# A change to a kernel

A Trainium2 kernel in raw Bass for eight cores. Each change is traced through the code before it is run; then its result is given, and at the end why.

## The inputs

From the reference program:

~~~python
kernel_name = 'mk_macaron_d1_jaxref_1024_a3c2a1'
def setup_inputs(seed: int = 0):
    np.random.seed(seed)
    _w = jnp.asarray
    def _L0_attn_setup():
        import jax, jax.numpy as jnp
        import numpy as np
        import math
        N_HEADS, D_HEAD, D_MODEL = (16, 64, 1024)
        B, S = (4, 2048)
        NEG_MASK = -100000.0
        key = jax.random.key(seed)
        ks = jax.random.split(key, 9)
        bound = math.sqrt(6.0 / (D_MODEL + D_HEAD))
        def w(k):
            return jax.random.uniform(k, (N_HEADS, D_MODEL, D_HEAD), jnp.float32, -bound, bound)
        return {'x': jax.random.normal(ks[0], (B, S, D_MODEL), jnp.float32), 'Q_w': w(ks[1]), 'Q_b': jnp.zeros((N_HEADS, D_HEAD), jnp.float32), 'K_w': w(ks[2]), 'K_b': jnp.zeros((N_HEADS, D_HEAD), jnp.float32), 'V_w': w(ks[3]), 'V_b': jnp.zeros((N_HEADS, D_HEAD), jnp.float32), 'O_w': jax.random.uniform(ks[4], (N_HEADS, D_HEAD, D_MODEL), jnp.float32, -bound, bound), 'O_b': jnp.zeros((D_MODEL,), jnp.float32)}
    _L0_attn_in = _L0_attn_setup()
    def _L0_ffn_setup():
        import jax, jax.numpy as jnp
        import numpy as np
        D_MODEL, D_FF, RANK = (1024, 4096, 256)
        B, S = (4, 4096)
        key = jax.random.key(seed)
        ks = jax.random.split(key, 7)
        return {'x': jax.random.normal(ks[0], (B, S, D_MODEL), dtype=jnp.float32), 'U1': jax.random.normal(ks[1], (D_MODEL, RANK), dtype=jnp.float32) * 0.02, 'V1': jax.random.normal(ks[2], (RANK, D_FF), dtype=jnp.float32) * 0.02, 'b1': jnp.zeros((D_FF,), dtype=jnp.float32), 'U2': jax.random.normal(ks[3], (D_FF, RANK), dtype=jnp.float32) * 0.02, 'V2': jax.random.normal(ks[4], (RANK, D_MODEL), dtype=jnp.float32) * 0.02, 'b2': jnp.zeros((D_MODEL,), dtype=jnp.float32)}
    _L0_ffn_in = _L0_ffn_setup()
    _d = {
        "L0_attn_x": _L0_attn_in["x"],
        "L0_attn_Q_w": _L0_attn_in["Q_w"],
        "L0_attn_Q_b": _L0_attn_in["Q_b"],
        "L0_attn_K_w": _L0_attn_in["K_w"],
        "L0_attn_K_b": _L0_attn_in["K_b"],
        "L0_attn_V_w": _L0_attn_in["V_w"],
        "L0_attn_V_b": _L0_attn_in["V_b"],
        "L0_attn_O_w": _L0_attn_in["O_w"],
        "L0_attn_O_b": _L0_attn_in["O_b"],
        "L0_ffn_U1": _L0_ffn_in["U1"],
        "L0_ffn_V1": _L0_ffn_in["V1"],
        "L0_ffn_b1": _L0_ffn_in["b1"],
        "L0_ffn_U2": _L0_ffn_in["U2"],
        "L0_ffn_V2": _L0_ffn_in["V2"],
        "L0_ffn_b2": _L0_ffn_in["b2"],
    }
    _x0 = _d["L0_attn_x"]
    _d["L0_attn_x"] = jax.random.normal(jax.random.fold_in(jax.random.key(seed), 1), (8, 2048, 1024), dtype=_x0.dtype)
    del _x0
    return _d
~~~

## The kernel

This version passes the check below. Parts that the changes do not touch are left out, as marked.

~~~python
import itertools
import numpy as np
import ml_dtypes
import concourse.bass as bass
import concourse.mybir as mybir
from concourse.bass_utils import run_bass_kernel_spmd
F32 = mybir.dt.float32
BF16 = mybir.dt.bfloat16
AF = mybir.ActivationFunctionType
OP = mybir.AluOpType
AX = mybir.AxisListType
S = 2048
D = 1024
NM = D // 128
NP = 8
# ... lines 16 to 18 left out
TC = 512
NCH = S // TC
EPS = 1e-5
KB = 1024
C_B1, C_B2, C_QB, C_KB, C_OB, NCOL = 0, 32, 40, 48, 56, 64
class Queue:
# ... lines 25 to 28 left out
        self.items = []
        self.passed = {}
    def need(self, *tokens):
        for t in tokens:
            if t is None:
                continue
            if isinstance(t, list):
                self.need(*t)
                continue
            sem, val = t
            if self.passed.get(id(sem), 0) >= val:
                continue
            self.passed[id(sem)] = val
            self.items.append(lambda e, sem=sem, val=val: e.wait_ge(sem, val))
    def do(self, fn):
        self.n += 1
        self.items.append(lambda e, fn=fn: fn(e).then_inc(self.sem, 1))
        return (self.sem, self.n)
    def run(self, fn):
        self.items.append(fn)
# ... lines 49 to 53 left out
class Landing:
    def __init__(self, nc, name):
        self.sem = nc.alloc_semaphore("d_" + name)
        self.n = 0
    def load(self, q, out, src):
        self.n += 16
        q.items.append(lambda e, out=out, src=src: e.dma_start(out, src).then_inc(self.sem, 16))
        return (self.sem, self.n)
def build_nc(debug=()):
# ... lines 63 to 70 left out
    d_wq = dram("wq", [NP, 128, NM, 128])
    d_wk = dram("wk", [NP, 128, NM, 128])
    d_wv = dram("wv", [NP, 128, NM, 128])
# ... lines 74 to 77 left out
    d_cf = dram("cf", [128, 2, 128])
# ... lines 79 to 84 left out
    s_mu = dram("smu", [NCH, TC], F32, "Internal")
    dbg = {n: dram("dbg_" + n, [NCH, 128, NM, TC], kind="ExternalOutput") for n in debug}
    PE, ACT, DVE, POOL, SP = (Queue(nc, n) for n in ("pe", "act", "dve", "pool", "sp"))
# ... lines 88 to 93 left out
    def at(name, shape, dt, off):
        return nc.alloc_sbuf_tensor_at(name, [128] + shape, dt, offset=off)
    R_X, R_YB, R_AT = region(64 * KB), region(32 * KB), region(32 * KB)
    R_V, R_QK, R_PT, R_W = region(24 * KB), region(24 * KB), region(8 * KB), region(16 * KB)
    R_SQ, R_RS, R_VAR = region(8 * KB), region(4 * KB), region(4 * KB)
    R_C = region(5 * KB)
    x = at("x", [NCH, NM, TC], F32, R_X)
    yb = at("yb", [NCH, NM, TC], BF16, R_YB)
    attn = at("attn", [NCH, NP, TC], BF16, R_AT)
    sq = at("sq", [NM, TC], BF16, R_SQ)
    rstd = at("rstd", [2, TC], F32, R_RS)
    var = at("var", [2, TC], F32, R_VAR)
    cbf = at("cb", [4, 128], BF16, R_C)
    sel = at("cfs", [2, 128], F32, R_C + KB)
# ... lines 108 to 113 stand in the diff
    mask = cbf[:, 2:4, :]
    epsc = small[:, 0:1]
    b2h = small[:, 1:9]
    nmax = small[:, 9:17]
    ucol = small[:, 17:21]
    nbias = small[:, 21:25]
# ... lines 120 to 125 stand in the diff
    t_cb = ld_cb.load(SP, cbf[:, :, :], d_cb)
    ld_x = [[Landing(nc, f"x{c}{i}") for i in range(4)] for c in range(NCH)]
    t_x = [[None] * 4 for _ in range(NCH)]
    def load_x(c, i):
        t_x[c][i] = ld_x[c][i].load(SP, x[:, c, 2 * i:2 * i + 2, :], d_x[c, :, 2 * i:2 * i + 2, :])
    t_eps = POOL.do(lambda e: e.memset(epsc, EPS))
    def ln_cast(c, i, xb, x_ready, free=None, q=DVE):
        q.need(x_ready, free)
        return q.do(lambda e: e.tensor_copy(xb[:, 2 * i:2 * i + 2, :], x[:, c, 2 * i:2 * i + 2, :]))
    def ln_square(q, i, src, ready, free, buf):
        o, a = buf[:, 2 * i:2 * i + 2, :], src[:, 2 * i:2 * i + 2, :]
        q.need(ready, free)
        if q is ACT:
            return q.do(lambda e: e.activation(o, a, AF.Square))
        return q.do(lambda e: e.tensor_tensor(o, a, a, OP.mult))
    def ln_sum(b, tiles, ready):
        PE.need(bank_free[b])
        t = None
        for m in range(NM):
            PE.need(ready[m // 2])
            f = lambda e, m=m: e.matmul(ps[:, b, :], ones, tiles[:, m, :], start=(m == 0), stop=(m == NM - 1))
            if m < NM - 1:
                PE.run(f)
            else:
                t = PE.do(f)
        return t
# ... lines 152 to 155 left out
        bank_free[b1] = ACT.do(lambda e: e.activation(rstd[:, slot, :], ps[:, b1, :], AF.Square))
# ... lines 157 to 159 left out
        bank_free[b2] = DVE.do(lambda e: e.tensor_tensor(var[:, slot, :], ps[:, b2, :], rstd[:, slot, :], OP.subtract))
# ... lines 161 to 180 left out
        bank_free[b] = t
# ... lines 182 to 192 left out
        bank_free[b] = None
# ... lines 194 to 223 left out
    def ffn_v2(F, c, m, b):
# ... lines 225 to 229 left out
        if m == NM - 1:
            F["qm_free"][c % 2] = t
        DVE.need(t, F["t_b2"], F["t_xin"][c, m])
        t = DVE.do(lambda e: e.scalar_tensor_tensor(
            x[:, c, m, :], ps[:, b, :], F["b2"][:, m:m + 1], x[:, c, m, :], OP.add, OP.add))
        bank_free[b] = t
        return t
    def new_ffn(**kw):
        F = dict(t_pb={}, t_gelu={}, t_u2={}, t_qm={}, pb_free=[None, None], qm_free=[None, None],
                 rstd0_free=None, t_xin={})
# ... lines 240 to 246 stand in the diff
    stg = at("stg", [NST, 1024], F32, R_V)
# ... lines 248 to 256 stand in the diff
    def stage(src):
        i = st_n[0] % NST
        st_n[0] += 1
        SP.need(st_free[i])
        return i, ld_st[i].load(SP, stg[:, i, :], src)
    u1_st = [stage(d_u1[i].rearrange("p c r -> p (c r)")) for i in range(2)]
    for i in range(4):
        load_x(0, i)
    t_cols = ld_cols.load(SP, cols[:, :], d_cols)
    t_of = ld_of.load(SP, onef[:, :], d_of)
    F1 = new_ffn(b2=b2c, u1=u1b, v1=v1b, u2=u2b, v2=v2b, hb=hb, pb=pb, qm=qm, t_v1=[None] * 8, t_u2w=[None] * 8)
# ... lines 268 to 271 left out
    def cast_v1u2(j):
        i, t = w_in["v1", j]
        DVE.need(t)
        st_free[i] = F1["t_v1"][j] = DVE.do(lambda e, i=i: e.tensor_copy(
            v1b[:, j].rearrange("p a f -> p (a f)"), stg[:, i, :]))
        i, t = w_in["u2", j]
        POOL.need(t)
        st_free[i] = F1["t_u2w"][j] = POOL.do(lambda e, i=i: e.tensor_copy(
            u2b[:, 4 * j:4 * j + 4, :].rearrange("p c r -> p (c r)"), stg[:, i, :]))
# ... lines 281 to 283 left out
    def center_v2():
        F1["t_v2"], F1["t_v2r"] = [], []
        for r in range(2):
            i, t_ld = w_in["v2", r]
            POOL.need(t_ld)
            F1["t_v2r"].append(POOL.do(lambda e, i=i, r=r: e.tensor_copy(v2r[:, r, :], stg[:, i, :])))
            DVE.need(t_ld)
# ... lines 291 to 297 stand in the diff
            st_free[i] = [t, F1["t_v2r"][r]]
            t = DVE.do(lambda e, r=r: e.tensor_copy(rmb[:, r, :], rmc[:, r:r + 1].broadcast_to([128, 128])))
            F1["t_v2"].append(t)
    def center_b2():
        DVE.need(t_b2h)
        t = DVE.do(lambda e: e.tensor_reduce(small[:, 37:38], b2h, AX.X, OP.add))
        PE.need(t, t_of, bank_free[6])
        t = PE.do(lambda e: e.matmul(ps[:, 6, 0:1], onef[:, :], small[:, 37:38], start=True, stop=True))
        DVE.need(t)
        t = DVE.do(lambda e: e.tensor_copy(mb2, ps[:, 6, 0:1]))
        bank_free[6] = t
# ... lines 309 to 313 left out
        u1_cast.append(DVE.do(lambda e, i=i: e.tensor_copy(
            u1b[:, 4 * i:4 * i + 4, :].rearrange("p c r -> p (c r)"), stg[:, u1_st[i][0], :])))
# ... lines 316 to 334 left out
        st_free[u1_st[i][0]] = t
    bank_free[0] = t
# ... lines 337 to 349 left out
    for i in range(4):
        t1 = pair_mm(5, lambda k: ones, xb0, i, cast0[i])
        if i == 3:
            t2 = pair_mm(6, lambda k: ones, sq, i, sq0[i])
        for m in range(2):
            tk[m] = pair_mm((7, 3)[m], lambda k, m=m: u1b[:, k, 128 * m:128 * (m + 1)], xb0, i, F1["t_u1"])
        if i < 3:
            pair_mm(6, lambda k: ones, sq, i, sq0[i])
    sq_free = t2
    t_r = ln_rstd(0, 1, ln_var(0, 5, t1, 6, t2, None))
# ... lines 360 to 367 stand in the diff
    ACT.do(lambda e: e.activation(small[:, 25:26], epsc, AF.Gelu_apprx_tanh))
    for j in range(3):
        load_v1u2(j)
    cast_v1u2(0)
    u1_evict(F1, 0, (7, 3), tk, t_r)
    load_v1u2(3)
    for i in range(2):
        load_x(1, i)
    DVE.need(t_cols)
    t_b2h = DVE.do(lambda e: e.tensor_scalar(b2h, cols[:, C_B2:C_B2 + 8], 0.5, None, OP.mult))
    t_yb = [None] * NCH
    sq1 = at("sq1", [NM, TC], BF16, R_W + 8 * KB)
    def ln1_prep(c, i):
        t = ln_cast(c, i, yb[:, c], t_x[c][i])
        L.setdefault(("c", c), []).append(t)
        L.setdefault(("s", c), []).append(ln_square(DVE, i, yb[:, c], t, L.get("sq1f"), sq1))
    def ln1_stat(c, b1, b2):
        a = ln_sum(b1, yb[:, c], L["c", c])
        b = ln_sum(b2, sq1, L["s", c])
        L["sq1f"] = b
        L["v", c] = ln_var(0, b1, a, b2, b, F1["rstd0_free"])
        keep_mean(c, b1, a)
# ... lines 390 to 396 stand in the diff
        t = PE.do(lambda e: e.matmul(ps[:, b, :], rmb[:, 1, :], qm[:, c % 2, 1, :], start=False, stop=True))
# ... lines 398 to 423 stand in the diff
        t = ln_rstd(lo, hi, [L.get(("v", c + 1)), L.get(("v2", c - 1))])
        if c >= 1:
            L["r2", c - 1] = t
        if c + 1 < NCH:
            tk = u1_chunk(F1, c + 1, banks, yb[:, c + 1], None)
            L["u1", c + 1] = tk
            u1_evict(F1, c + 1, banks, tk, t)
    L["u1", 0] = tk
    extra = {}
    def put(c, s, fn, *args):
        extra.setdefault(NF * c + s, []).append(lambda: fn(*args))
# ... lines 435 to 483 left out
    ld_sc = [Landing(nc, f"sc{i}") for i in range(4)]
    t_sc = []
    def keep_weights():
        SP.need(F1["t_v1"], F1["t_u2w"], F1["t_u1"], F1["t_v2r"])
        t_sc.extend([ld_sc[0].load(SP, s_v1, v1b[:, :, :, :]), ld_sc[1].load(SP, s_u2, u2b[:, :, :]),
                     ld_sc[2].load(SP, s_u1, u1b[:, :, :]), ld_sc[3].load(SP, s_v2, v2r[:, :, :])])
    put(1, 9, keep_weights)
    V = [at(f"V{i}", [16, 2, 192], BF16, R_V + 12 * KB * i) for i in range(2)]
    QZ = [at(f"QZ{i}", [2, S], BF16, R_QK + 12 * KB * i) for i in range(2)]
    KM = [at(f"KM{i}", [S], BF16, R_QK + 12 * KB * i + 8 * KB) for i in range(2)]
    pt = at("pt", [4, 2, TC], BF16, R_PT)
    wqk = at("wqk", [2, NM, 128], BF16, R_W)
# ... lines 496 to 502 stand in the diff
    t_w = {}
    wq_free = [None, None]
    wv_free = [None]
    vslot_free = [None, None]
    t_V = {}
    t_QK = {}
# ... lines 509 to 514 stand in the diff
    def soon(ns, fn):
        agenda.append((now[0] + ns, fn))
    def run_due(upto=None):
        t = now[0] if upto is None else upto
        for a in [a for a in agenda if a[0] <= t]:
            agenda.remove(a)
            a[1]()
    def main_bank():
        ab_n[0] += 1
        return 6 + ab_n[0] % 2
    def side_bank():
        return 6 + (ab_n[0] + 1) % 2
    def w_load(i, src, free=None):
        SP.need(w_stage_free[i], free)
        return ld_w[i].load(SP, wst[:, i], src)
    def w_cast(i, t_ld, dst, free):
# ... lines 531 to 539 stand in the diff
            f = lambda e, k=k: e.matmul(ps[:, b, :], wqk[:, which, k, :], yb[:, ch, k, :],
                                        start=(k == 0), stop=(k == NM - 1))
            if k < NM - 1:
                PE.run(f)
                yield 1
            else:
# ... lines 546 to 557 stand in the diff
                r = slice(64 * h, 64 * h + 64)
                toks.append(DVE.do(lambda e, r=r, h=h: e.tensor_scalar(
                    QZ[s][r, h, csl], ps[r, b, :], cols[r, C_QB + p:C_QB + p + 1], None, OP.add)))
        elif q is ACT:
            toks.append(ACT.do(lambda e: e.activation(
                KM[s][:, csl], ps[:, b, :], AF.Identity, bias=cols[:, C_KB + p:C_KB + p + 1])))
        else:
            toks.append(DVE.do(lambda e: e.tensor_scalar(
# ... lines 566 to 573 stand in the diff
                    tn = DVE.do(lambda e, r=r, h=h: e.tensor_tensor(
                        nsq[r, n, :], QZ[s][r, h, csl], QZ[s][r, h, csl], OP.mult))
            else:
                tn = DVE.do(lambda e: e.tensor_tensor(nsq[:, n, :], KM[s][:, csl], KM[s][:, csl], OP.mult))
            L["n", p, which, ch] = (n, tn)
        if p == 0:
            squares()
# ... lines 581 to 593 stand in the diff
        bank_free[b] = t
        L["m", p] = t
        yield 1
    def bound(p):
        DVE.need(L["m", p])
        t = DVE.do(lambda e: e.tensor_reduce(ucol[:, 0:2], nmax.rearrange("p (a b) -> p a b", a=2), AX.X, OP.max))
        DVE.need(t)
        t = DVE.do(lambda e: e.scalar_tensor_tensor(ucol[:, 2:3], ucol[:, 0:1], 1e-12, ucol[:, 1:2],
                                                    OP.max, OP.mult))
        DVE.need(t)
        t = DVE.do(lambda e: e.tensor_scalar(ucol[:, 2:3], ucol[:, 2:3], 1e-30, None, OP.max))
        L["b", p] = t
    def bound_root(p):
        ACT.need(L["b", p])
        t = ACT.do(lambda e: e.activation(ucol[:, 3:4], ucol[:, 2:3], AF.Ln))
        ACT.need(t)
        L["u", p] = ACT.do(lambda e: e.activation(ucol[:, 3:4], ucol[:, 3:4], AF.Exp, scale=0.5))
    def bound_out(p):
        b = side_bank()
        PE.need(L["u", p], bank_free[b], t_cf)
        for h in range(2):
            f = lambda e, h=h: e.matmul(ps[:, b, h:h + 1], sel[:, h, :], ucol[:, 3:4], start=True, stop=True)
            if h == 0:
                PE.run(f)
            else:
                t = PE.do(f)
        DVE.need(t, L.get(("qkend", p - 2)))
        t = DVE.do(lambda e: e.tensor_copy(nbias[:, 2 * (p % 2):2 * (p % 2) + 2], ps[:, b, 0:2]))
# ... lines 622 to 629 stand in the diff
            for k in range(NM):
                f = lambda e, k=k, kt=kt, o=o: e.matmul(
                    ps[:, b, o:o + 256], yb[:, kt // 4, k, 128 * (kt % 4):128 * (kt % 4 + 1)],
                    wvb[:, k, :], start=(k == 0), stop=(k == NM - 1))
                if k < NM - 1:
                    PE.run(f)
                    if k % 2:
                        yield 1
                else:
                    t = PE.do(f)
                    if kt == kt0:
                        yield 1
        DVE.need(t, vslot_free[gr % 2], t_vb[0])
        dst = V[gr % 2][:, kt0:kt0 + 2, :, :].rearrange("p t a (h d) -> p (t a) h d", h=3)[:, :, 0:3:2, :]
        td = DVE.do(lambda e: e.tensor_tensor(
            dst, ps[:, b, :].rearrange("p (a h d) -> p a h d", a=4, h=2),
            vbr[:, :].rearrange("p (a h d) -> p a h d", a=4, h=2), OP.add))
        t_V[gr, kt0] = t_V[gr, kt0 + 1] = td
        bank_free[b] = td
        if kt0 == 14:
            wv_free[0] = t
        yield 1
    def norm_mid(p, main, which):
        u = 0
        for _ in main:
            yield 1
            u += 1
            if u == 4:
                for w, ch in which:
                    yield from norm(p, w, ch)
    def go(gen):
        for _ in gen:
            pass
    def wqk_load(p, which):
        L["wl", p, which] = w_load(which, (d_wq if which == 0 else d_wk)[p])
    def wqk_cast(p, which):
        t_w["qk"[which], p] = w_cast(which, L["wl", p, which], wqk[:, which], wq_free[which])
    def wv_load(gr, j):
        L["vl", gr, j] = w_load(j, d_wv[2 * gr + j])
    def wv_cast(gr, j):
        t_w.setdefault(("v", gr), []).append(
            w_cast(j, L["vl", gr, j], wvb[:, :, 128 * j:128 * (j + 1)], wv_free[0]))
    t_vb = [None]
    def vb_load(gr):
        SP.need(L.get(("vbuse", gr - 1)))
        ld_vb.load(SP, vbr[:, 0:256], d_vb[0:1, 256 * gr:256 * (gr + 1)].partition_broadcast(128))
# ... lines 676 to 682 stand in the diff
            r = slice(64 - 64 * h, 128 - 64 * h)
# ... lines 684 to 744 stand in the diff
    for p in range(NP):
        for it, (c, h) in enumerate(ORDER7 if p == NP - 1 else ORDER):
            n = 2 * c + 2
            for r in range(n):
                steps.append((p, c, h, r, n, 8 * p + it))
    t_s, t_e, t_av = {}, {}, {}
    LR_free = [L["rstd1_free"], L["rstd1_free"]]
    later = {}
    t_at = {}
    LAG = 3
    def tile_cols(c, kt):
        return max(0, 128 * (kt - 4 * c))
    def qk_step(i):
        p, c, h, r, n, it = steps[i]
# ... lines 759 to 765 stand in the diff
        for j in range(2):
            kt = 2 * r + j
            f = lambda e, j=j, kt=kt: e.matmul(
                ps[:, 2 * sl + j, lo:TC], KM[s][:, 128 * kt:128 * (kt + 1)],
                QZ[s][:, h, TC * c + lo:TC * (c + 1)], start=True, stop=True)
            if j == 0:
                PE.run(f)
            else:
# ... lines 774 to 785 stand in the diff
            v = pt[:, i % 4, :, :].rearrange("p a (b t) -> p (a b) t", t=128)[:, f:f + 6:5, :]
            POOL.need(t_e[i])
            L["pt", i] = POOL.do(lambda e, v=v: e.tensor_tensor(v, v, mask, OP.mult))
        if r == n - 1 and (i + 1 == len(steps) or steps[i + 1][0] != p):
            L["qkend", p] = t_e[i]
            qk_free[s] = t
    def av_step(i):
        p, c, h, r, n, it = steps[i]
        gr, pr = p // 2, p % 2
        b = 4 + it % 2
        if r == 0:
            PE.need(bank_free[b])
        PE.need(L["pt", i], [t_V[gr, 2 * r + j] for j in range(2)], t_one)
        t = None
        for j in range(2):
            kt = 2 * r + j
# ... lines 802 to 810 left out
        t_av[i] = t
# ... lines 812 to 821 left out
        def multiply():
            DVE.need(tn, t_sc)
            td = DVE.do(lambda e: e.tensor_tensor(attn[vr, c, p, :], ps[vr, b, :], LR[q][vr, :], OP.mult))
            bank_free[b] = td
            LR_free[q] = td
            t_at[p, c, h] = td
        if i + 1 < len(steps) and steps[i + 1][4] == 2:
            invert()
            later.setdefault(i + LAG + 1, []).append(multiply)
        else:
            later.setdefault(i + LAG + 1, []).append(invert)
            later.setdefault(i + LAG + 2, []).append(multiply)
# ... lines 834 to 839 stand in the diff
        more = p + 2 < NP
        mains = [(lambda w=w, ch=ch: qk_proj(p + 1, w, ch)) for w in range(2) for ch in range(4)]
        if gr < 4:
            mains += [(lambda kt=kt: v_proj(gr, kt)) for kt in range(8 * (p % 2), 8 * (p % 2) + 8, 2)]
        after = {}
        if new:
            def new_v():
                vb_load(gr)
                for j in range(2):
                    wv_load(gr, j)
            after[-1] = new_v
            after[3] = lambda: [wv_cast(gr, j) for j in range(2)]
        if more:
            after[4] = lambda: wqk_load(p + 2, 0)
# ... lines 854 to 859 stand in the diff
        def one_norm(n):
            nonlocal root_at, bank_at
            if ("n", p + 1, n // 4, n % 4) not in L:
                run_due(1e12)
            yield from norm(p + 1, n // 4, n % 4)
            bank_at = now[0] + 1300
            if n == 7:
                bound(p + 1)
                root_at = now[0] + 2300
        def small(n, u):
            nonlocal root_at
            if pend and now[0] >= max(bank_at, square_at.get(pend[0], 1e12)) and (u <= 5 or n >= 9):
                yield from one_norm(pend.pop(0))
            elif root_at is not None and ("u", p + 1) not in L and now[0] >= root_at:
                bound_root(p + 1)
                root_at += 900
            elif root_at is not None and ("u", p + 1) in L and now[0] >= max(root_at, bank_at) and u <= 5:
                root_at = None
                yield from bound_out(p + 1)
        for n, mk in enumerate(mains):
            u = 0
# ... lines 881 to 887 stand in the diff
                square_at[n] = now[0] + (3800 if n < 4 else 2900)
            if n in after:
                after[n]()
        while pend:
            yield from one_norm(pend.pop(0))
        if ("b", p + 1) in L and ("u", p + 1) not in L:
            bound_root(p + 1)
        if p + 1 not in t_nb:
            yield from bound_out(p + 1)
        if gr < 4 and p % 2:
            L["vbuse", gr] = t_V[gr, 15]
# ... lines 899 to 909 left out
    F2 = new_ffn(b2=b2h, t_b2=t_b2h, u1=u1c, v1=v1c, u2=u2c, v2=v2c, hb=hb2, pb=pb2, qm=qm2)
# ... lines 911 to 940 left out
        bank_free[b] = t
# ... lines 942 to 1022 left out
    win, acc, want, share = None, 0, 0, {}
    def spread(p, first, last, units):
        spare = []
        for k in range(first, last):
            i = 40 * p + k
            r, n = steps[i][3:5]
            act = 580 if r == n - 1 else 1020
            pe = 218 if r == n - 1 else 431
            for d, t in ((0, 600), (1, 620)):
                j = i - LAG - d
                if j >= 0 and steps[j][3] == steps[j][4] - 1:
                    act += t
            if i >= LAG:
                r, n = steps[i - LAG][3:5]
                pe += 218 if r == n - 1 else 380 if r == n - 2 else 431
            spare.append(act - pe)
        lo, hi = -2000.0, 8000.0
        for _ in range(60):
            mid = (lo + hi) / 2
            lo, hi = (mid, hi) if sum(max(0.0, mid + v) for v in spare) < 216.0 * units else (lo, mid)
        f = [max(0.0, hi + v) / 216.0 for v in spare]
        f = [0.5 * f[j] + 0.25 * (f[max(j - 1, 0)] + f[min(j + 1, len(f) - 1)]) for j in range(len(f))]
        return dict(zip(range(first, last), itertools.accumulate(f)))
    def pull(upto):
        nonlocal acc
        while acc < upto:
            got = next(win, None)
            if not got:
                return
            acc += got
            now[0] += 216 * got
            run_due()
    for i in range(len(steps) + LAG + 3):
        if i < len(steps):
            p, c, h, r, n, it = steps[i]
            k = i - 40 * p
            if k == 0:
                if win is not None:
                    pull(10 ** 6)
                if p == NP - 1:
                    L["ybend"] = wq_free
                    L["qk6"] = qk_free[1]
                    L["xb3f", 0] = qk_free[1]
                    L["xb3f", 1] = wos_free
# ... lines 1067 to 1077 stand in the diff
                    t_c0[0] = 1e12
            if (p, k) == (NP - 1, 9):
# ... lines 1080 to 1085 stand in the diff
            pull(10 ** 6)
            for b in range(4):
                bank_free[b] = t_e[len(steps) - 1 - (1 if (len(steps) - 1) % 2 != b // 2 else 0)]
            win, acc = tail7(), 0
        for fn in later.pop(i, []):
            fn()
        tight = False
        if LAG <= i < len(steps) + LAG:
            j = i - LAG
            tight = steps[j][3] == 0 and j > 0 and steps[j - 1][4] == 2 and i < len(steps)
        if tight:
            pull(want)
# ... lines 1098 to 1101 left out
        elif len(steps) <= i < len(steps) + LAG:
            pull((14, 28, 42)[i - len(steps)])
    ACT.do(lambda e: e.activation(small[:, 25:26], epsc, AF.Gelu_apprx_tanh))
    go(win)
    F2["t_v2"] = None
    SP.need(t_av[len(steps) - 1], t_at[7, 3, 1])
    F2["t_v2"] = ld_sc[3].load(SP, v2c[:, :, :], s_v2)
    F2["qm_free"] = [[t_av[len(steps) - 1]], [t_av[len(steps) - 1]]]
    for g in range(-4, 0):
        F2["t_u2"][g] = t_av[len(steps) - 1]
    F2["pb_free"][1] = wos_free
    ld_out = Landing(nc, "out")
    mu2 = at("mu2", [2, TC], F32, R_V + 20 * KB)
    ld_mu2 = [Landing(nc, f"mu2{i}") for i in range(2)]
    t_mu2 = {}
    def mean_load(c):
        SP.need(L["mud", 2], L["mud", 3], t_av[len(steps) - 1], [F2["t_xin"][c - 2, m] for m in range(NM)] if c >= 2 else None)
        t_mu2[c] = ld_mu2[c % 2].load(SP, mu2[:, c % 2, :], s_mu[c:c + 1, :].partition_broadcast(128))
    def mean_in(c, m):
        POOL.need(t_mu2[c], L["c3", c][m // 2], t_x2[c][m])
        F2["t_xin"][c, m] = POOL.do(lambda e: e.tensor_tensor(
            x[:, c, m, :], x[:, c, m, :], mu2[:, c % 2, :], OP.add))
    def out_tile(c, m, b):
        t = ffn_v2(F2, c, m, b)
        SP.need(t)
        ld_out.load(SP, d_out[c, :, m, :], x[:, c, m, :])
    def f2_stat(c, b1, b2):
        a = ln_sum(b1, xb3[c % 2], L["c3", c])
        b = ln_sum(b2, sq, L["s3", c])
        L["sq3f"] = b
        L["v3", c] = ln_var(0, b1, a, b2, b, F2["rstd0_free"])
# ... lines 1133 to 1154 left out
    SP.need((ld_out.sem, ld_out.n))
# ... lines 1156 to 1200 left out
~~~

## The check

Each version is built for the chip and then run in the instruction-level simulator with its race detector on. The run must end, and the outputs must be finite and agree with the reference within bounds. A version can fail by a data race, a semaphore race, a deadlock, NaN or inf, wrong values, a read of memory that it has not written, or a refusal by the build. The simulator fills memory that was never written with NaN and refuses most reads of bytes that still belong to an earlier tile. The race detector takes semaphore waits and drains, with what follows from them, as order. Queue order serves between TensorE's matmuls and transposes, except in the row-tile case below; on another engine it does not order a compute instruction's write after an earlier compute instruction's read, whatever the distance. It also counts as data races, when nothing orders them, two engines on one PSUM bank and 32-partition quadrant, reads included; two matmuls from different row tiles of one tiling mode into one bank and quadrant; and two Pool instructions in which different Q7 cores both read or both write the same 16 partitions, the cores being counted from each operand's start partition. A wait on an engine's compute instruction covers its earlier compute instructions. Most reads of SBUF or PSUM bytes last written under another tensor's name are refused, padding included.

## Change 1, to the kernel above

~~~diff
--- before.py
+++ after.py
@@ -108,6 +108,7 @@
     cols = at("cols", [NCOL], F32, R_C + 2 * KB)
     small = at("small", [40], F32, R_C + 2 * KB + 256)
     onef = at("onef", [128], F32, R_C + 2 * KB + 448)
+    small2 = at("small2", [16], F32, R_C + 2 * KB + 960)
     vbr = at("vbr", [512], F32, R_C + 3 * KB)
     ones = cbf[:, 0, :]
     blk2 = cbf[:, 1, :]
@@ -120,6 +121,9 @@
     b2c = small[:, 26:34]
     mb2 = small[:, 34:35]
     rmc = small[:, 35:37]
+    nb0 = small2[:, 0:8]
+    uc0 = small2[:, 8:12]
+    km0 = small2[:, 12:16]
     ps = nc.alloc_psum_tensor("ps", [128, 8, 512], F32)
     bank_free = {b: None for b in range(8)}
     ld_cb, ld_cf, ld_of, ld_cols, ld_vb = (Landing(nc, n) for n in ("cb", "cf", "of", "cols", "vb"))
@@ -240,7 +244,7 @@
         F.update(kw)
         return F
     u1b = at("u1b", [NM, RK], BF16, R_PT)
-    v2b = at("v2b", [2, D], BF16, R_PT + 4 * KB)
+    v2b = at("v2b", [2, D], BF16, R_V + 16 * KB)
     v1b = at("v1b", [8, 2, 512], BF16, R_AT)
     u2b = at("u2b", [NF, RK], BF16, R_AT + 16 * KB)
     NST = 6
@@ -248,9 +252,11 @@
     hb = at("hb", [4, TC], BF16, R_QK)
     pb = at("pb", [2, 2, TC], BF16, R_QK + 4 * KB)
     qm = at("qm", [2, 2, TC], BF16, R_QK + 8 * KB)
-    mu = at("mu", [2, TC], F32, R_QK + 20 * KB)
+    mu01 = at("mu01", [2, TC], F32, R_QK + 20 * KB)
+    mu23 = at("mu23", [2, TC], F32, R_V + 20 * KB)
+    mu = [mu01[:, 0, :], mu01[:, 1, :], mu23[:, 0, :], mu23[:, 1, :]]
     v2r = at("v2r", [2, D], BF16, R_W)
-    rmb = at("rmb", [2, 128], BF16, R_V + 23 * KB)
+    rmb = at("rmb", [2, 128], BF16, R_V + 15 * KB)
     ld_st = [Landing(nc, f"st{i}") for i in range(NST)]
     st_free = [None] * NST
     st_n = [0]
@@ -291,7 +297,7 @@
             t = DVE.do(lambda e, i=i, r=r: e.tensor_reduce(rmc[:, r:r + 1], stg[:, i, :], AX.X, OP.add))
             DVE.need(t)
             t = DVE.do(lambda e, r=r: e.tensor_scalar(rmc[:, r:r + 1], rmc[:, r:r + 1], 1.0 / D, None, OP.mult))
-            DVE.need(t, st_free[5])
+            DVE.need(t, st_free[3], st_free[4])
             t = DVE.do(lambda e, i=i, r=r: e.tensor_scalar(
                 v2b[:, r, :], stg[:, i, :], rmc[:, r:r + 1], None, OP.subtract))
             F1["t_v2"].append(t)
@@ -360,8 +366,8 @@
     t_mu = {}
     ld_mu = [Landing(nc, f"mu{i}") for i in range(2)]
     def keep_mean(c, b, tok):
-        DVE.need(tok, L.get(("mud", c - 2)))
-        t_mu[c] = DVE.do(lambda e: e.tensor_copy(mu[:, c % 2, :], ps[:, b, :]))
+        DVE.need(tok, st_free[5] if c >= 2 else None)
+        t_mu[c] = DVE.do(lambda e: e.tensor_copy(mu[c], ps[:, b, :]))
         bank_free[b] = [bank_free[b], t_mu[c]]
     L = {"sqf": sq_free, ("c", 0): cast0}
     keep_mean(0, 5, t1)
@@ -390,7 +396,7 @@
     def x_center(c, m):
         POOL.need(t_mu[c], L["c", c][m // 2])
         F1["t_xin"][c, m] = POOL.do(lambda e: e.tensor_tensor(
-            x[:, c, m, :], x[:, c, m, :], mu[:, c % 2, :], OP.subtract))
+            x[:, c, m, :], x[:, c, m, :], mu[c], OP.subtract))
     def mean_out(c, b):
         PE.need(F1["t_qm"][c], F1["t_v2"], bank_free[b])
         PE.run(lambda e: e.matmul(ps[:, b, :], rmb[:, 0, :], qm[:, c % 2, 0, :], start=True, stop=False))
@@ -398,26 +404,32 @@
         F1["qm_free"][c % 2] = t
         DVE.need(t, F1["t_b2"], [F1["t_xin"][c, m] for m in range(NM)])
         t = DVE.do(lambda e: e.scalar_tensor_tensor(
-            mu[0:1, c % 2, :], ps[0:1, b, :], mb2[0:1, :], mu[0:1, c % 2, :], OP.add, OP.add))
+            mu[c][0:1], ps[0:1, b, :], mb2[0:1, :], mu[c][0:1], OP.add, OP.add))
         bank_free[b] = t
         SP.need(t)
-        L["mud", c] = ld_mu[c % 2].load(SP, s_mu[c:c + 1, :], mu[0:1, c % 2, :])
+        L["mud", c] = ld_mu[c % 2].load(SP, s_mu[c:c + 1, :], mu[c][0:1])
     def ln2_tile(c, m, b):
         t = ffn_v2(F1, c, m, b)
         if m % 2:
-            q = ACT if c == NCH - 1 else POOL
-            L.setdefault(("s2", c), []).append(ln_square(q, m // 2, x[:, c], t, L["sqf"], sq))
+            def square():
+                q = ACT if c == NCH - 1 else POOL
+                L.setdefault(("s2", c), []).append(ln_square(q, m // 2, x[:, c], t, L["sqf"], sq))
+            if c == NCH - 1:
+                soon(1500, square)
+            else:
+                square()
     def ln2_stat(c, b):
         L["sqf"] = t = ln_sum(b, sq, L["s2", c])
         DVE.need(t, L.get("rstd1_free"))
         bank_free[b] = L["v2", c] = DVE.do(lambda e: e.tensor_copy(var[:, 1, :], ps[:, b, :]))
-    def ln2_scale(c, m, q=DVE):
+    def ln2_scale(c, m, q=DVE, slot=1):
         q.need(L["r2", c], L["u1", c])
-        t = q.do(lambda e: e.tensor_tensor(yb[:, c, m, :], x[:, c, m, :], rstd[:, 1, :], OP.mult))
+        t = q.do(lambda e: e.tensor_tensor(yb[:, c, m, :], x[:, c, m, :], rstd[:, slot, :], OP.mult))
         L.setdefault(("y", c), []).append(t)
         if m == NM - 1:
             t_yb[c] = L["y", c]
-            L["rstd1_free"] = L["y", c]
+            if slot == 1:
+                L["rstd1_free"] = L["y", c]
     def f1_break(c, banks):
         lo = 0 if c + 1 < NCH else 1
         hi = 2 if c >= 1 else 1
@@ -496,7 +508,7 @@
     wvb = at("wvb", [NM, 256], BF16, R_W + 4 * KB)
     wst = at("wst", [2, NM, 128], F32, R_W + 8 * KB)
     nsq_a = at("nsq_a", [8, TC], BF16, R_SQ)
-    nsq_b = at("nsq_b", [4, TC], BF16, R_PT)
+    nsq_b = at("nsq_b", [3, TC], BF16, R_V + 12 * KB)
     LR = [at("LR0", [TC], F32, R_RS + 2 * KB), at("LR1", [TC], F32, R_VAR + 2 * KB)]
     ld_w = [Landing(nc, f"w{i}") for i in range(2)]
     w_stage_free = [None, None]
@@ -509,6 +521,8 @@
     qk_free = [None, None]
     t_nb = {}
     nsq_free = [t_sc] * 8
+    nsqb_free = [None] * 3
+    nsqb_n = [0]
     ab_n = [0]
     now = [0.0]
     agenda = []
@@ -531,9 +545,9 @@
         POOL.need(t_ld, free)
         w_stage_free[i] = POOL.do(lambda e: e.tensor_copy(dst, wst[:, i]))
         return w_stage_free[i]
-    def qk_proj(p, which, ch, q=DVE):
+    def qk_proj(p, which, ch, q=DVE, b=None):
         s = (p + 1) % 2
-        b = main_bank()
+        b = main_bank() if b is None else b
         PE.need(t_w["qk"[which], p], t_yb[ch], bank_free[b])
         t = None
         for k in range(NM):
@@ -546,12 +560,16 @@
                 t = PE.do(f)
         if ch == NCH - 1:
             wq_free[which] = t
-        n = 4 * which + ch if p else 2 * (ch % 2) + which
-        nsq = nsq_b if p == 0 else nsq_a
+        if p == 0:
+            n = nsqb_n[0] % 3
+            nsqb_n[0] += 1
+        else:
+            n = 4 * which + ch
+        nsq, nfree = (nsq_b, nsqb_free) if p == 0 else (nsq_a, nsq_free)
         csl = slice(TC * ch, TC * (ch + 1))
         q.need(t, qk_free[s], t_cols)
         if p == 0 and which == 1:
-            q.need(L["mud", 2 if ch < 2 else 3])
+            q.need(L["mud", 0 if ch < 2 else 1])
         toks = []
         if which == 0:
             for h in range(2):
@@ -566,8 +584,9 @@
                 KM[s][:, csl], ps[:, b, :], cols[:, C_KB + p:C_KB + p + 1], None, OP.add)))
         bank_free[b] = toks[-1]
         t_QK.setdefault(p, []).extend(toks)
+        t_QK[p, which, ch] = toks
         def squares():
-            DVE.need(toks, nsq_free[n])
+            DVE.need(toks, nfree[n] if p or nfree[n] else st_free[3])
             if which == 0:
                 for h in range(2):
                     r = slice(64 * h, 64 * h + 64)
@@ -581,13 +600,13 @@
         else:
             soon(1300, squares)
         yield 1
-    def norm(p, which, ch):
+    def norm(p, which, ch, b=None):
         n, tn = L["n", p, which, ch]
-        nsq = nsq_b if p == 0 else nsq_a
-        b = side_bank()
+        nsq, nfree = (nsq_b, nsqb_free) if p == 0 else (nsq_a, nsq_free)
+        b = side_bank() if b is None else b
         PE.need(tn, bank_free[b])
         t = PE.do(lambda e: e.matmul(ps[:, b, :], blk2, nsq[:, n, :], start=True, stop=True))
-        nsq_free[n] = t
+        nfree[n] = t
         DVE.need(t)
         j = 4 * which + ch
         t = DVE.do(lambda e: e.tensor_reduce(nmax[:, j:j + 1], ps[:, b, :], AX.X, OP.max))
@@ -622,8 +641,47 @@
         bank_free[b] = t
         t_nb[p] = t
         yield 1
-    def v_proj(gr, kt0):
-        b = main_bank()
+    def bound0(cs):
+        for c in cs:
+            kc = km0[:, c:c + 1]
+            DVE.need(L["m", 0])
+            if c == 0:
+                t = DVE.do(lambda e, kc=kc: e.tensor_copy(kc, nmax[:, 4:5]))
+            else:
+                t = DVE.do(lambda e, c=c, kc=kc: e.tensor_tensor(kc, km0[:, c - 1:c], nmax[:, 4 + c:5 + c], OP.max))
+            DVE.need(t)
+            t = DVE.do(lambda e, c=c, kc=kc: e.scalar_tensor_tensor(
+                uc0[:, c:c + 1], nmax[:, c:c + 1], 1e-12, kc, OP.max, OP.mult))
+        DVE.need(t)
+        v = uc0[:, cs[0]:cs[-1] + 1]
+        L["b0", cs[0]] = DVE.do(lambda e: e.tensor_scalar(v, v, 1e-30, None, OP.max))
+    def bound0_root(cs):
+        v = uc0[:, cs[0]:cs[-1] + 1]
+        ACT.need(L["b0", cs[0]])
+        t = ACT.do(lambda e: e.activation(v, v, AF.Ln))
+        ACT.need(t)
+        L["u0", cs[0]] = ACT.do(lambda e: e.activation(v, v, AF.Exp, scale=0.5))
+    def bound0_out(cs):
+        b, n = side_bank(), len(cs)
+        v = uc0[:, cs[0]:cs[-1] + 1]
+        PE.need(L["u0", cs[0]], bank_free[b], t_cf)
+        for h in range(2):
+            f = lambda e, h=h: e.matmul(ps[:, b, n * h:n * h + n], sel[:, h, :], v, start=True, stop=True)
+            if h == 0:
+                PE.run(f)
+            else:
+                t = PE.do(f)
+        DVE.need(t)
+        t = DVE.do(lambda e: e.tensor_copy(
+            nb0.rearrange("p (h c) -> p h c", h=2)[:, :, cs[0]:cs[-1] + 1],
+            ps[:, b, 0:2 * n].rearrange("p (h c) -> p h c", h=2)))
+        bank_free[b] = t
+        for c in cs:
+            t_nb0[c] = t
+        yield 1
+    t_nb0 = {}
+    def v_proj(gr, kt0, b=None):
+        b = main_bank() if b is None else b
         PE.need(t_w["v", gr], t_yb[kt0 // 4], bank_free[b])
         for kt in (kt0, kt0 + 1):
             o = 256 * (kt - kt0)
@@ -676,7 +734,7 @@
         t_vb[0] = ld_vb.load(SP, vbr[:, 256:512], d_vb[0:1, 256 * gr:256 * (gr + 1)].partition_broadcast(128))
     t_one, t_z = [], []
     def v_ones(i):
-        POOL.need(st_free, L.get(("rmb", i)))
+        POOL.need(st_free, L.get(("v1f", i)))
         t_one.append(POOL.do(lambda e: e.memset(V[i][:, :, :, 64:128], 1.0)))
     def q_zeros(i):
         for h in range(2):
@@ -684,61 +742,102 @@
             POOL.need(POOL.drained())
             t_z.append(POOL.do(lambda e, h=h, r=r: e.memset(QZ[i][r, h, :], 0.0)))
         POOL.need(POOL.drained())
-    def first_loads():
+    first = [(d_wq, 0, wqk[:, 0]), (d_wk, 0, wqk[:, 1]), (d_wv, 0, wvb[:, :, 0:128]), (d_wv, 1, wvb[:, :, 128:256])]
+    t_first = {}
+    def first_load(n):
+        i = n % 3
+        SP.need(st_free[i])
+        t_first[n] = ld_st[i].load(SP, stg[:, i, :], first[n][0][first[n][1]].rearrange("p a f -> p (a f)"))
+    def first_cast(n):
+        i = n % 3
+        POOL.need(t_first[n], t_sc)
+        dst = first[n][2]
+        st_free[i] = POOL.do(lambda e: e.tensor_copy(dst, stg[:, i, :].rearrange("p (a f) -> p a f", a=NM)))
+        if n < 2:
+            t_w["qk"[n], 0] = st_free[i]
+        else:
+            t_w.setdefault(("v", 0), []).append(st_free[i])
+    def first_stage():
         w_stage_free[0] = w_stage_free[1] = L["sq1f"]
         for w in range(2):
-            wqk_load(0, w)
-        vb_load(0)
+            wqk_load(1, w)
     t_cf = []
-    put(1, 20, v_ones, 0)
-    put(2, 20, q_zeros, 1)
-    put(3, 1, first_loads)
-    put(3, 1, lambda: t_cf.append(ld_cf.load(SP, sel[:, :, :], d_cf)))
-    for w in range(2):
-        put(3, 6 + w, wqk_cast, 0, w)
-    for j in range(2):
-        put(3, 10, wv_load, 0, j)
-        put(3, 17, wv_cast, 0, j)
-    put(3, 23, lambda: [go(v_proj(0, kt)) for kt in (0, 2)])
-    put(3, 24, lambda: [wqk_load(1, w) for w in range(2)])
+    for n in range(3):
+        put(1, 10, first_load, n)
+    put(1, 12, vb_load, 0)
+    put(1, 12, lambda: t_cf.append(ld_cf.load(SP, sel[:, :, :], d_cf)))
+    for n in range(4):
+        put(2, n, first_cast, n)
+        if n == 0:
+            put(2, 0, first_load, 3)
+    put(2, 4, v_ones, 0)
+    put(2, 5, q_zeros, 1)
+    put(2, 22, first_stage)
+    put(2, 18, lambda: go(qk_proj(0, 0, 0, b=5)))
+    put(2, 25, lambda: go(qk_proj(0, 1, 0, b=7)))
+    put(2, 27, lambda: go(norm(0, 0, 0, 5)))
+    put(2, 28, lambda: go(norm(0, 1, 0, 6)))
+    put(2, 29, lambda: go(v_proj(0, 0, 7)))
+    put(2, 31, lambda: go(v_proj(0, 2, 5)))
+    put(3, 16, lambda: go(qk_proj(0, 0, 1, b=5)))
+    put(3, 19, lambda: go(qk_proj(0, 1, 1, b=6)))
+    put(3, 21, lambda: go(norm(0, 0, 1, 7)))
+    put(3, 23, lambda: go(v_proj(0, 4, 5)))
+    put(3, 24, lambda: go(v_proj(0, 6, 7)))
+    put(3, 25, lambda: go(norm(0, 1, 1, 6)))
+    put(3, 27, bound0, (0, 1))
     vslot_free = [t_one, t_one]
     stream(F1, NCH)
-    qk_free[1] = t_z[:2]
     POOL.need(F1["t_u2"][127], F1["t_gelu"][127])
     q_zeros(0)
-    go(qk_proj(0, 0, 0))
-    for m in range(NM):
-        ln2_tile(3, m, (5, 3, 4, 0, 1, 2)[m % 6])
-    mean_out(3, 5)
-    L["rmb", 1] = F1["qm_free"][1]
-    for kt in (4, 6):
-        go(v_proj(0, kt))
-    go(qk_proj(0, 1, 0, ACT))
-    L["sqf"] = t = ln_sum(3, sq, L["s2", 3])
-    ACT.need(t, t_eps, L["rstd1_free"])
-    bank_free[3] = t = ACT.do(lambda e: e.activation(var[:, 1, :], ps[:, 3, :], AF.Ln, bias=epsc))
-    ACT.need(t)
-    L["r2", 3] = ACT.do(lambda e: e.activation(rstd[:, 1, :], var[:, 1, :], AF.Exp, scale=-0.5))
-    go(norm_mid(0, qk_proj(0, 0, 1), [(0, 0)]))
-    for m in range(NM):
-        ln2_scale(3, m, POOL if m % 2 else DVE)
-    go(norm_mid(0, qk_proj(0, 1, 1, ACT), [(1, 0)]))
-    go(norm_mid(0, qk_proj(0, 0, 2), [(0, 1)]))
-    go(norm_mid(0, qk_proj(0, 1, 2, ACT), [(1, 1)]))
-    go(norm_mid(0, v_proj(0, 8), [(0, 2)]))
-    go(v_proj(0, 10))
-    go(norm_mid(0, qk_proj(0, 0, 3), [(1, 2)]))
-    wqk_cast(1, 0)
-    go(qk_proj(0, 1, 3, ACT))
-    wqk_cast(1, 1)
-    v_ones(1)
-    go(norm_mid(0, v_proj(0, 12), [(0, 3)]))
-    go(norm_mid(0, v_proj(0, 14), [(1, 3)]))
-    bound(0)
-    bound_root(0)
-    L["vbuse", 0] = t_V[0, 15]
-    go(bound_out(0))
-    qk_free[0] = t_z[2:]
+    for b in range(3):
+        bank_free[b] = [F1["t_gelu"][g] for g in range(125, 128) if g % 3 == b]
+    bound0_root((0, 1))
+    def bridge():
+        yield from bound0_out((0, 1))
+        for m in range(NM):
+            ln2_tile(3, m, main_bank())
+            yield 1
+            yield 1
+        mean_out(3, main_bank())
+        L["v1f", 1] = [F1["qm_free"][1], L["mud", 2], L["mud", 3]]
+        qk_free[0] = [t_z[2:], F1["qm_free"][1]]
+        yield 1
+        yield 1
+        yield from qk_proj(0, 0, 2)
+        yield from qk_proj(0, 1, 2, ACT)
+        if len(L["s2", 3]) < 4:
+            run_due(1e12)
+        b = main_bank()
+        L["sqf"] = t = ln_sum(b, sq, L["s2", 3])
+        def root():
+            ACT.need(t, t_eps, F1["rstd0_free"])
+            bank_free[b] = tl = ACT.do(lambda e: e.activation(var[:, 0, :], ps[:, b, :], AF.Ln, bias=epsc))
+            ACT.need(tl)
+            L["r2", 3] = ACT.do(lambda e: e.activation(rstd[:, 0, :], var[:, 0, :], AF.Exp, scale=-0.5))
+            for m in range(NM):
+                ln2_scale(3, m, POOL if m % 2 else DVE, 0)
+        for m in range(NM):
+            yield 1
+        root()
+        yield from norm_mid(0, v_proj(0, 8), [(0, 2)])
+        yield from norm_mid(0, v_proj(0, 10), [(1, 2)])
+        bound0((2,))
+        soon(1500, lambda: bound0_root((2,)))
+        yield from qk_proj(0, 0, 3)
+        wqk_cast(1, 0)
+        if ("u0", 2) not in L:
+            run_due(1e12)
+        yield from bound0_out((2,))
+        yield from qk_proj(0, 1, 3, ACT)
+        wqk_cast(1, 1)
+        yield from norm_mid(0, v_proj(0, 12), [(0, 3)])
+        yield from norm_mid(0, v_proj(0, 14), [(1, 3)])
+        bound0((3,))
+        soon(1500, lambda: bound0_root((3,)))
+        L["vbuse", 0] = t_V[0, 15]
+        L["v1f", 1].append(nsqb_free)
+        v_ones(1)
     ORDER = [(0, 0), (1, 0), (0, 1), (1, 1), (2, 0), (2, 1), (3, 0), (3, 1)]
     ORDER7 = [(0, 0), (0, 1), (1, 0), (1, 1), (2, 0), (2, 1), (3, 0), (3, 1)]
     steps = []
@@ -759,7 +858,9 @@
         s = (p + 1) % 2
         lo = 256 if r == n - 1 else 0
         sl = i % 2
-        PE.need(t_e.get(i - 2), t_QK[p])
+        if p == 0:
+            PE.need(t_z, t_QK[0, 0, c], [t_QK[0, 1, j] for j in range(c + 1)])
+        PE.need(t_e.get(i - 2), t_QK[p] if p else None)
         if i < 2:
             PE.need(bank_free[2 * sl], bank_free[2 * sl + 1])
         t = None
@@ -774,12 +875,13 @@
                 t = PE.do(f)
         now[0] += 218 if r == n - 1 else 431
         t_s[i] = t
-        ACT.need(t, t_av.get(i - 4), t_nb[p])
+        ACT.need(t, t_av.get(i - 4), t_nb[p] if p else t_nb0[c])
+        bias = nbias[:, 2 * (p % 2) + h:2 * (p % 2) + h + 1] if p else nb0[:, 4 * h + c:4 * h + c + 1]
         if i < 4:
             ACT.need(t_sc)
         t_e[i] = ACT.do(lambda e: e.activation(
             pt[:, i % 4, :, lo:TC], ps[:, 2 * sl:2 * sl + 2, lo:TC], AF.Exp,
-            bias=nbias[:, 2 * (p % 2) + h:2 * (p % 2) + h + 1], scale=0.125))
+            bias=bias, scale=0.125))
         L["pt", i] = t_e[i]
         if r >= n - 2:
             f = 0 if r == n - 2 else 2
@@ -834,6 +936,10 @@
         if i + 1 == len(steps) or steps[i + 1][0] != p:
             if p % 2:
                 vslot_free[gr % 2] = [t]
+    def bound0_last():
+        if ("u0", 3) not in L:
+            run_due(1e12)
+        yield from bound0_out((3,))
     def window(p):
         gr = p // 2 + 1
         new = p % 2 == 0 and gr < 4
@@ -854,6 +960,8 @@
             after[6] = lambda: wqk_cast(p + 2, 0)
             after[8] = lambda: wqk_load(p + 2, 1)
             after[10] = lambda: wqk_cast(p + 2, 1)
+        if p == 0:
+            yield from bridge()
         if -1 in after:
             after[-1]()
         pend, square_at, bank_at, root_at = list(range(8)), {}, 0.0, None
@@ -881,7 +989,9 @@
             for _ in mk():
                 yield 1
                 u += 1
-                if u < 8:
+                if p == 0 and n == 0 and u == 7:
+                    yield from bound0_last()
+                elif u < 8:
                     yield from small(n, u)
             bank_at = now[0] + (2300 if n < 4 else 1500)
             if n < 8:
@@ -1067,11 +1177,12 @@
                 win = window(p) if p < NP - 1 else window7()
                 acc = 0
                 if p == 0:
-                    share = spread(p, 4, 39, 96 + 9)
+                    share = {k: 6.0 * (k + 1) for k in range(12)}
+                    share.update({k: 72 + v for k, v in spread(p, 12, 37, 24 + 96 + 9).items()})
                 elif p < NP - 2:
-                    share = spread(p, 0, 39, 96 + 9)
+                    share = spread(p, 0, 37, 96 + 9)
                 elif p == NP - 2:
-                    share = spread(p, 0, 37, 64 + 9 + 3)
+                    share = spread(p, 0, 35, 64 + 9)
                 else:
                     share = {k: min(14, 1.8 * k) for k in range(9)}
                     share.update({k: 14 + v for k, v in spread(p, 9, 40, 210).items()})
@@ -1080,6 +1191,8 @@
                 t_c0[0] = 0.0
             if (p, k) in hooks:
                 hooks[p, k]()
+            while p == 0 and c not in t_nb0:
+                pull(acc + 1)
             qk_step(i)
             want = share.get(k, 0)
         elif i == len(steps):
~~~

### Trace

1. Hunks in order.
- `small2` (64 B at R_C+2 KB+960) with `nb0`, `uc0`, `km0`.
- `v2b` to R_V+16 KB, `rmb` to R_V+15 KB, chunks 2 and 3 of `mu` to `mu23` at R_V+20 KB.
- `center_v2` waits on slots 3 and 4. `keep_mean` drops the `mud` c-2 wait.
- `mean_out` uses `mu[c]`, still with `ld_mu[c % 2]`. The squares of `ln2_tile(3)` are delayed. `ln2_scale` takes a slot.
- `nsq_b` has 3 rows at R_V+12 KB. K projection waits on `mud` 0 or 1. Banks can be given to `qk_proj`, `norm`, `v_proj`.
- `bound0*` computes per-chunk biases. The first weights go through `stg` slots 0..2. Projections move into chunks 2 and 3.
- `bridge` interleaves the rest with attention pair 0. Per-chunk waits in `qk_step`; shares change.

2. Do the small tensors collide? `onef` runs from +448 to +960 and `small2` from +960 to +1024, where `vbr` starts (R_C+3 KB). They are disjoint.

3. Do the R_V moves overwrite live staging? `stg` slot i is at 4i KB. The stages are u1 (2), v1/u2 (16) and v2 (2); with v2 last, v2 takes n=18,19, slots 0 and 1. `rmb` (15..15.5 KB) lies in slot 3, `v2b` (16..20) in slot 4, `mu23` (20..24) in slot 5, `nsq_b` (12..15) in slot 3. The guards are `DVE.need(t, st_free[3], st_free[4])`, `st_free[5] if c >= 2` and `st_free[3]` on first use. The put lines for staging are left out; on what is printed these close.

4. Who overwrites V[1] (12..24 KB)? `v_ones(1)` comes last in `bridge` and waits on `L["v1f", 1]`: `qm_free[1]` (the last PE read of `v2b`/`rmb`), `mud` 2 and 3, and `nsqb_free`. Values for V[1] wait on `t_one`. V[0] covers slots 0..2; `v_ones(0)` at (2,4) follows the four casts and waits on `st_free`.

5. Are the three `nsq_b` rows reused safely? Projections take rows 0,1 | 2,0 | 1,2 | 0,1. Row 0 for (1,1) waits for norm(0,0); row 1 for (0,2) waits for norm(1,0); the last pair waits for norm(1,1) and norm(0,2). These tokens exist at emission, since each pair's norms come earlier.

6. `bound0`: c=0 copies `nmax[:, 4]` and waits before reading `kc`. c=1 reads `km0[:, 0]`, already waited for. c=2 and c=3 wait on a newer `L["m", 0]`, a later DVE token, so `km0` is complete. Does norm for pair 1 overwrite `nmax` before the reads finish? That DVE write waits for PE, which waited for a DVE square issued after `bound0((3,))`. It is ordered.

7. QZ[1]: `qk_free[1] = t_z[:2]` is gone. The zeros use partitions 64-64h up; projection writes partitions 64h up of row h. They are disjoint, and `qk_step` waits on `t_z`. QZ[0]/KM[0] for pair 1 wait on `t_z[2:]` and `qm_free[1]`, set before the window's projections.

8. Emission order in pair 0. Step k=0 pulls until `t_nb0[0]` exists; `bound0_root((0, 1))` is already queued. Chunk 2 starts at k=12 and pulls until `bound0_out((2,))`, after V tiles 8..11. Chunk 3 pulls until `bound0_last`, at u=7 of a projection that yields 8 times. By then V through 15 exists. No ACT wait depends on a later ACT item.

9. rstd slot 0 for chunk 3: `root` waits on `t`, whose PE sum waited for ACT squares queued after the chunk-3 `ln_rstd`, and on `rstd0_free`. LR0/LR1 are slot 1 and wait on `rstd1_free`, now y of chunk 2. That closes.

10. KM[1] lies over `mu01`: token chunks 0 and 1 cover `mu01[0]`, and 2 and 3 cover `mu01[1]`. The waits are `L["mud", 0]` and `L["mud", 1]`. These name the right bytes, but the semaphore values must be checked. `ld_mu[0]` has chunk 0 (value 16) and chunk 2 (32); `ld_mu[1]` has chunk 1 (16) and chunk 3 (32).

11. Is the chunk-2 DMA issued before anyone has seen 16 on `ld_mu[0]`? At (2,25) `qk_proj(0, 1, 0, b=7)` makes DVE wait for 16. `mean_out(2)` belongs after chunk 2 and goes through DVE, then `SP.need(t)`. So the second DMA follows the observed first one. This pair is ordered.

12. Is the same true of `ld_mu[1]`? The old `keep_mean` had `DVE.need(tok, L.get(("mud", c - 2)))`, so chunk 3 waited for 16. That line now waits on `st_free[5]`. (3,19) takes ch=1, thus `mud` 0. The first printed wait for `mud` 1 is the ch=2 K projection, `yield from qk_proj(0, 1, 2, ACT)`.

13. In `bridge`, `mean_out(3, main_bank())` comes before that projection. It runs `SP.need(t)` and `ld_mu[1].load(...)`, adding the second 16. Its predecessors are PE, the x_center tokens, `t_b2` and a DVE add; none waits for chunk 1's store. The ACT wait for 16 can therefore run with both stores outstanding.

14. Does queue order rescue it? Both stores leave from SP. The Trainium skill's DMA page says that completion is not FIFO per issuing engine and that two in-flight DMAs on one semaphore can fill each other's count. A sum of 16 may contain chunk-3 completions, so it does not prove that chunk 1's store has read `mu01[1]`. ACT then overwrites row 0 of those bytes with KM[1] chunk 2. Before the change the waits for K were 16 (chunk 2) and 32 (chunk 3)-type final tokens with an ordered predecessor; that protection is gone here.

15. Could another wait intervene? `L["v1f", 1]` uses `mud` 3, value 32, later on POOL. `mean_load` is later still. Hidden put lines cannot be guessed at; no printed line closes it.

16. Forecast: buffers, banks and biases appear ordered. The fault met first is the wait for 16 on `ld_mu[1]`, which increments of either the chunk-1 or the chunk-3 store can meet. It is structural on every schedule, and a semaphore race is the likeliest report; the overwrite of `mu01[1]` as a data race is its consequence.

Verdict before the run: it fails with a semaphore race (chance of passing: 12 in 100).

### Result

The version failed with a semaphore race.

~~~text
SemaphoreRace: Activation (I-5870) waits for semaphore $133 d_mu1 >= 16, which can be met by SP (I-174) (incremented it to 16) and also by SP (I-181) (incremented it to 32): on hardware the wait may pass after either.
~~~

## Trying a fix

Steps 12 to 14 found it: on `d_mu1`, chunk 1's store (I-174) reaches 16 and chunk 3's (I-181) reaches 32, unordered, while Activation (I-5870) waits for 16. `keep_mean` dropped that order. A repair can hold each later store behind chunk c-2's count; `mean_out` serves both semaphores.

~~~diff
--- before.py
+++ after.py
@@ -407,5 +407,5 @@
             mu[c][0:1], ps[0:1, b, :], mb2[0:1, :], mu[c][0:1], OP.add, OP.add))
         bank_free[b] = t
-        SP.need(t)
+        SP.need(t, L.get(("mud", c - 2)))
         L["mud", c] = ld_mu[c % 2].load(SP, s_mu[c:c + 1, :], mu[c][0:1])
     def ln2_tile(c, m, b):
~~~

SP now sees 16 before issuing the store that raises the same semaphore to 32. The later increments are therefore ordered after those that the K projection's wait counted, whether or not Activation has passed it. The earlier store was issued long before, so no cycle of waits arises, and no semaphore or memory is added. The remaining risk is a second fault behind this one, in the bank reuse or the staging slots that rest on left-out lines. Chance of passing: 72 in 100.

The patched version passed the check.

The pass confirms that the SP wait removes the race on `d_mu1` and that no second fault stops the run in the simulator; the patched version was not run on a chip. It cures the fault. SP's later DMAs now also queue behind chunk c-2's store. On `ld_mu[0]` the wait was not tested alone, and step 11 already finds order there. That the earlier store was issued "long before" rests on left-out lines.

## Why change 1 failed

The Trainium skill's DMA page gives the rule: two DMAs in flight on one semaphore can fill each other's count. Before the change, `keep_mean` waited for `mud` c-2, and K waited for `mud` 2 or 3, both 32, so neither wait was exposed.

By that page the hazard exists on a chip: K could overwrite `mu01[1]` while chunk 1's store reads it. Actual harm is unlikely if left-out lines issue that store early; not run.

The trace in hindsight. The forecast was right. Steps 12 and 13 decided it: the removed `keep_mean` wait, then the second store emitted before Activation's wait for 16.

Step 14 is false in "the waits for K were 16 (chunk 2) and 32 (chunk 3)-type": `mud` 2 and `mud` 3 were each the second load on their semaphore, so both were 32.

The result settles step 15's doubt: no left-out line ordered the two increments. Step 3's slots for v2 ("n=18,19") rested on left-out staging order, and step 11's placement of `mean_out(2)` on left-out `put` lines. The overwrite of step 14, which step 16 names as a data race, is a consequence that the message does not report.

To carry over. When a change removes a buffer-reuse wait or moves a wait to an earlier DMA's token, check whether another DMA on the same semaphore can already be issued before that wait, and whether the issuing engine's waits include the earlier count, directly or through another engine's instruction.
